# A change to a kernel

A Trainium2 kernel in Tile for eight cores. Each change is traced through the code before it is run; then its result is given, and at the end why.

## The inputs

From the reference program:

~~~python
kernel_name = 'mk_flamingo_gated_d2_seqx_r4_e2530a'
~~~

The reference program's inputs, by name, type and shape, before any split over the cores:

~~~text
x: bfloat16 [8, 112, 256]
ctx_1024: bfloat16 [8, 375, 256]
g_xattn: bfloat16 [2]
g_ffn: bfloat16 [2]
L0_xattn_Wq: bfloat16 [256, 256]
L0_xattn_Wkv: bfloat16 [256, 512]
L0_xattn_Wp: bfloat16 [256, 256]
L0_xattn_bp: bfloat16 [256]
L0_xattn_ln_g: bfloat16 [16]
L0_xattn_ln_b: bfloat16 [16]
L0_ffn_weight: bfloat16 [256, 256]
L0_ffn_aux_weight1: bfloat16 [256, 256]
L0_ffn_aux_weight2: bfloat16 [256, 256]
L0_ffn_bias: bfloat16 [256]
L1_xattn_Wq1: bfloat16 [256, 512]
L1_xattn_Wk1: bfloat16 [256, 512]
L1_xattn_Wv1: bfloat16 [256, 512]
L1_xattn_Wk2: bfloat16 [256, 512]
L1_xattn_Wv2: bfloat16 [256, 512]
L1_xattn_Wo: bfloat16 [512, 256]
L1_xattn_bo: bfloat16 [256]
L1_ffn_gate_w: bfloat16 [8, 256]
L1_ffn_gate_up_proj: bfloat16 [8, 2048, 256]
L1_ffn_down_proj: bfloat16 [8, 256, 1024]
~~~

## The kernel

This version passes the check below. Lines that stand in the diff are not repeated here, as marked.

~~~python
import concourse.bass as bass
from concourse import mybir
BF = mybir.dt.bfloat16
F32 = mybir.dt.float32
A = mybir.ActivationFunctionType
OP = mybir.AluOpType
X = mybir.AxisListType.X
GROUP = [list(range(8))]
EPS = 1e-5
ALL = ("core_a", "core_b", "hbm")
T, C = 112, 375
def input_shard_spec():
    return {
        "x": (ALL, None, None),
        "ctx_1024": (ALL, None, None),
        "L1_ffn_gate_up_proj": (ALL, None, None),
        "L1_ffn_down_proj": (ALL, None, None),
    }
def kernel(tc, ins, outs):
    nc = tc.nc
    out = outs[0]
    with (
        tc.sbuf_pool(name="w", bufs=1) as wp,
        tc.sbuf_pool(name="sb", bufs=1) as sp,
        tc.sbuf_pool(name="rot", bufs=3) as rp,
        tc.psum_pool(name="ps", bufs=1) as pp,
    ):
        n_ps = [0]
        def psum(tag, shape, dt=F32):
            n_ps[0] += 1
            return pp.tile(shape, dt, tag=tag, name=f"{tag}{n_ps[0]}", bufs={"s": 2, "st": 2}.get(tag, 1))
        def sb(name, shape, dt=BF):
            return sp.tile(shape, dt, name=name, tag=name)
        def wload(key, n, eng=nc.sync):
            t = wp.tile([128, ins[key].shape[0] // 128, n], BF, name=key + "_t", tag=key)
            eng.dma_start(out=t[:], in_=ins[key].rearrange("(k p) n -> p k n", p=128))
            return t
        def row(ap):
            return ap.rearrange("(o n) -> o n", o=1)
# ... lines 40 to 119 stand in the diff
            nc.gpsimd.affine_select(
# ... lines 121 to 146 stand in the diff
            for c in range(3):
# ... lines 148 to 233 stand in the diff
                nc.tensor.matmul(
# ... lines 235 to 242 stand in the diff
            s = psum("s", [T, 2, 512])
            for j in range(2):
                r = 32 * (2 * jj + j)
                nc.tensor.matmul(
                    s[:, j, 0:C], QT[r : r + 16, i, :], KT[r : r + 16, i, :], start=True, stop=True, tile_position=(r, 0)
# ... lines 248 to 292 stand in the diff
        nc.vector.tensor_tensor(
# ... lines 294 to 395 stand in the diff
            s = psum("s", [T, 2, 512])
            for j in range(2):
                nc.tensor.matmul(
                    s[:, j, 0:487], QT1[64 * j : 64 * j + 64, i, :], KT1[64 * j : 64 * j + 64, i, 13:500],
                    start=True, stop=True, tile_position=(64 * j, 0),
                )
            m = rp.tile([T, 2], F32, tag="nm", name=f"nm{i}")
# ... lines 403 to 426 stand in the diff
                    nc.tensor.matmul(
                        sts[j][:, c, :], KT1[64 * j : 64 * j + 64, i, c * 125 : (c + 1) * 125],
# ... lines 429 to 434 stand in the diff
                nc.tensor.matmul(
                    st[:, 1:4, :], ones[0:T, 0:125], nm[i][:, j, :].unsqueeze(1).broadcast_to([T, 3, T]),
                    start=False, stop=True, skip_group_check=True,
                )
                p = rp.tile([125, 4, T], BF, tag="p1", name=f"p1_{2*i+j}", bufs=4)
                nc.scalar.activation(p[:], st[:], A.Exp)
                pend.append((2 * i + j, p))
# ... lines 442 to 478 stand in the diff
        nc.vector.tensor_scalar(h3f[:], x3[:], mv3[:, 0:1], rs3[:], op0=OP.subtract, op1=OP.mult)
        h3l = sb("h3l", [T, 256])
        nc.vector.tensor_tensor(h3l[:], h3f[:], h3[:], op=OP.subtract)
        hTl = sb("hTl", [128, 2, T])
        transpose2(hTl[:], h3l[:])
        gwT = sb("gwT", [128, 2, 8])
        p = psum("m", [128, 2, 8], BF)
# ... lines 486 to 491 stand in the diff
        for half in range(2):
            rs = slice(4 * half, 4 * half + 4)
            act = rp.tile([128, 8, 4, T], BF, tag="act", name=f"act{half}", bufs=2)
            acts.append(act)
            for it in range(8):
                gu = psum("s", [128, 2, 512])
                for z in range(2):
                    for k in range(2):
                        nc.tensor.matmul(
                            gu[:, z, 0 : 4 * T].rearrange("p (r t) -> p r t", r=4),
                            guT[:, k, z * 1024 + it * 128 : z * 1024 + (it + 1) * 128], hv[:, k, rs, :],
                            start=(k == 0), stop=(k == 1),
                        )
                sg = rp.tile([128, 4 * T], BF, tag="sg", name=f"sg{half}_{it}")
                nc.scalar.activation(sg[:], gu[:, 0, 0 : 4 * T], A.Silu)
                nc.vector.tensor_tensor(act[:, it].rearrange("p r t -> p (r t)"), gu[:, 1, 0 : 4 * T], sg[:], op=OP.mult)
        for half in range(2):
            for rr in range(4):
                y = psum(("st", "o", "st", "m")[rr], [T, 256])
                for it in range(8):
                    nc.tensor.matmul(y[:], acts[half][:, it, rr, :], dnT[:, it, :], start=(it == 0), stop=(it == 7))
                if rr % 2:
# ... lines 514 to 539 stand in the diff
            inc = cc.remote_dma_broadcast_einops(yrecv[:], ysend[:], remote_sem=recv, rearrange="R P S F -> S P R F")
            cc.wait_inc(recv, inc, acquire=[yrecv[:]])
        yo = psum("st", [T, 256])
        for e in range(8):
            nc.tensor.matmul(yo[:], dgw[:, e, :], yrecv[:, e, :], start=(e == 0), stop=(e == 7))
        fin = sb("fin", [T, 256])
        nc.vector.tensor_tensor(fin[:], yo[:], x3[:], op=OP.add)
        full = sb("full", [T, 8, 256])
        with tc.collective(replica_groups=GROUP, shared_outs=[full[:]], sems=1) as cc:
            (recv,) = cc.sems
            inc = cc.remote_dma_broadcast_einops(full[:], fin[:], remote_sem=recv, repeat="R p f -> S p R f")
            cc.wait_inc(recv, inc, acquire=[full[:]])
        nc.sync.dma_start(out=out[:, :, :].rearrange("r p f -> p r f"), in_=full[:])
~~~

## The check

Each version is built for the chip and then run in the instruction-level simulator with its race detector on. The run must end, and the outputs must be finite and agree with the reference within bounds. A version can fail by a data race, a semaphore race, a deadlock, NaN or inf, wrong values, a read of memory that it has not written, or a refusal by the build. The simulator fills memory that was never written with NaN and refuses most reads of bytes that still belong to an earlier tile. Tile gives a tile its slot at its first write; tiles of one tag take their slots in the order in which the code first writes them, while other ready work may be reordered; a deadlock over slots is found when the kernel is built.

## Change 1, to the kernel above

~~~diff
--- before.py
+++ after.py
@@ -40,80 +40,69 @@
         ctx_t = sb("ctx_t", [125, 3, 256])
         nc.sync.dma_start(out=ctx_t[:], in_=ins["ctx_1024"][0].rearrange("(c p) f -> p c f", p=125))
         x_t = sb("x_t", [T, 256])
-        nc.scalar.dma_start(out=x_t[:], in_=ins["x"][0])
+        nc.sync.dma_start(out=x_t[:], in_=ins["x"][0])
         wkv = wload("L0_xattn_Wkv", 512)
-        wq = wload("L0_xattn_Wq", 256, nc.scalar)
-        wk2 = wload("L1_xattn_Wk2", 512)
+        wq = wload("L0_xattn_Wq", 256)
         gb = sb("gb", [17, 2])
-        nc.gpsimd.memset(gb[:, 0:1], 1.0)
-        nc.gpsimd.memset(gb[:, 1:2], 0.0)
-        nc.sync.dma_start(out=gb[0:16, 0:1], in_=ins["L0_xattn_ln_g"].rearrange("(p o) -> p o", o=1))
-        nc.sync.dma_start(out=gb[0:16, 1:2], in_=ins["L0_xattn_ln_b"].rearrange("(p o) -> p o", o=1))
-        wv2 = wload("L1_xattn_Wv2", 512)
-        gt = sb("gt", [T, 4])
-        nc.sync.dma_start(out=gt[:, 0:2], in_=row(ins["g_xattn"]).broadcast_to([T, 2]))
-        nc.sync.dma_start(out=gt[:, 2:4], in_=row(ins["g_ffn"]).broadcast_to([T, 2]))
+        gbb = sb("gbb", [T, 2, 16])
         fw = wload("L0_ffn_weight", 256)
         fa1 = wload("L0_ffn_aux_weight1", 256)
         fa2 = wload("L0_ffn_aux_weight2", 256)
+        wk2 = wload("L1_xattn_Wk2", 512)
         wpj = wload("L0_xattn_Wp", 256)
         bias = sb("bias", [1, 2, 256])
-        nc.sync.dma_start(out=bias[:, 0, :], in_=row(ins["L0_xattn_bp"]))
-        nc.sync.dma_start(out=bias[:, 1, :], in_=row(ins["L1_xattn_bo"]))
+        gt = sb("gt", [T, 4])
         fbias = sb("fbias", [T, 256])
-        nc.sync.dma_start(out=fbias[:], in_=row(ins["L0_ffn_bias"]).broadcast_to([T, 256]))
-        gw = sb("gw", [8, 256])
-        nc.sync.dma_start(out=gw[:], in_=ins["L1_ffn_gate_w"][:, :])
+        wv2 = wload("L1_xattn_Wv2", 512)
+        wq1 = wload("L1_xattn_Wq1", 512)
+        wk1 = wload("L1_xattn_Wk1", 512)
+        wv1 = wload("L1_xattn_Wv1", 512)
         gun = wp.tile([128, 16, 256], BF, name="gun", tag="gun")
         for z in range(2):
             nc.sync.dma_start(
                 out=gun[:, 8 * z : 8 * z + 8, :],
                 in_=ins["L1_ffn_gate_up_proj"][0, 1024 * z : 1024 * (z + 1), :].rearrange("(i p) h -> p i h", p=128),
             )
-        wq1 = wload("L1_xattn_Wq1", 512)
-        wk1 = wload("L1_xattn_Wk1", 512)
-        wv1 = wload("L1_xattn_Wv1", 512)
         wo = wload("L1_xattn_Wo", 256)
         dnn = wp.tile([128, 2, 1024], BF, name="dnn", tag="dnn")
         nc.sync.dma_start(out=dnn[:], in_=ins["L1_ffn_down_proj"][0].rearrange("(k p) i -> p k i", p=128))
-        epsc = sb("epsc", [128, 1], F32)
-        nc.vector.memset(epsc[:], EPS)
-        warm = sb("warm", [128, 1], F32)
-        nc.scalar.preload_act_table_set("natural_log_exp_and_others")
+        gw = sb("gw", [8, 256])
+        nc.sync.dma_start(out=gw[:], in_=ins["L1_ffn_gate_w"][:, :])
+        order = tc.manual_schedule(
+            engines={mybir.EngineType.PE, mybir.EngineType.Activation, mybir.EngineType.DVE, mybir.EngineType.Pool}
+        )
+        order.__enter__()
         ident = sb("ident", [128, 128])
         nc.gpsimd.memset(ident[:], 0.0)
         nc.gpsimd.affine_select(
             out=ident[:], in_=ident[:], compare_op=OP.not_equal, fill=1.0, base=0,
             pattern=[[-1, 128]], channel_multiplier=1,
         )
+        nc.gpsimd.memset(gb[:, 0:1], 1.0)
+        nc.gpsimd.memset(gb[:, 1:2], 0.0)
+        nc.scalar.preload_act_table_set("natural_log_exp_and_others")
+        nc.scalar.dma_start(out=gb[0:16, 0:1], in_=ins["L0_xattn_ln_g"].rearrange("(p o) -> p o", o=1))
+        nc.scalar.dma_start(out=gb[0:16, 1:2], in_=ins["L0_xattn_ln_b"].rearrange("(p o) -> p o", o=1))
+        nc.scalar.dma_start(out=gbb[:, 0, :], in_=row(ins["L0_xattn_ln_g"]).broadcast_to([T, 16]))
+        nc.scalar.dma_start(out=gbb[:, 1, :], in_=row(ins["L0_xattn_ln_b"]).broadcast_to([T, 16]))
+        epsc = sb("epsc", [128, 1], F32)
+        nc.vector.memset(epsc[:], EPS)
+        warm = sb("warm", [128, 1], F32)
         ones = sb("ones", [128, 128])
-        nc.gpsimd.memset(ones[:], 1.0)
+        nc.vector.memset(ones[:], 1.0)
         q_nat = sb("q_nat", [T, 16, 32])
         nc.vector.memset(q_nat[:], 0.0)
         k_nat = sb("k_nat", [125, 3, 16, 32])
         nc.vector.memset(k_nat[:], 0.0)
-        nc.vector.memset(k_nat[:, :, :, 16:17], 0.25)
+        nc.vector.memset(k_nat[:, :, :, 16:17], 1.0)
         sel = sb("sel", [17, 4, 32])
         nc.gpsimd.memset(sel[:], 0.0)
         nc.gpsimd.affine_select(
             out=sel[:], in_=sel[:], compare_op=OP.not_equal, fill=1.0, base=0,
             pattern=[[0, 4], [-1, 32]], channel_multiplier=1,
         )
-        mhalf = sb("mhalf", [128, 1], F32)
-        nc.gpsimd.memset(mhalf[:], -0.5)
         v0 = sb("v0", [125, 3, 16, 17])
         nc.gpsimd.memset(v0[:, :, :, 16:17], 1.0)
-        onep = sb("onep", [T, 125])
-        nc.gpsimd.memset(onep[:], 1.0)
-        nc.gpsimd.memset(onep[:, 0:13], 0.0)
-        v1 = sb("v1", [125, 4, 8, 65])
-        nc.gpsimd.memset(v1[:, :, :, 64:65], 1.0)
-        nc.gpsimd.affine_select(
-            out=v1[:, 0, :, 64], in_=v1[:, 0, :, 64], compare_op=OP.is_ge, fill=0.0, base=-13,
-            pattern=[[0, 8]], channel_multiplier=1,
-        )
-        hpad = sb("hpad", [128, 2, 125])
-        nc.gpsimd.memset(hpad[:], 0.0)
         cen = sb("cen", [128, 2, 256])
         nc.gpsimd.memset(cen[:], -1.0 / 256)
         for k in range(2):
@@ -121,26 +110,29 @@
                 out=cen[:, k, :], in_=cen[:, k, :], compare_op=OP.not_equal, fill=1.0 - 1.0 / 256, base=128 * k,
                 pattern=[[-1, 256]], channel_multiplier=1,
             )
-        rs1_ins = [None]
-        def ln_stats(src, name, pool_pow):
+        def warm_pe(n):
+            p = psum("m", [128, 128])
+            for _ in range(n):
+                nc.tensor.matmul(p[:], ident[:], ident[:], start=True, stop=True)
+        def ln_stats(src, name, on_act=False):
             st = rp.tile([T, 6], F32, tag="ln_st", name=name + "_st")
             nc.vector.bn_stats(st[:], src)
             mv = rp.tile([T, 2], F32, tag="ln_mv", name=name + "_mv")
             nc.vector.bn_aggr(mv[:], st[:])
             rs = rp.tile([T, 1], F32, tag="ln_rs", name=name + "_rs")
-            ve = rp.tile([T, 1], F32, tag="ln_ve", name=name + "_ve")
-            if pool_pow:
-                nc.vector.tensor_scalar_add(ve[:], mv[:, 1:2], EPS)
-                nc.gpsimd.tensor_tensor(rs[:], ve[:], mhalf[0:T, :], op=OP.pow)
+            if on_act:
+                ve = rp.tile([T, 1], F32, tag="ln_ve", name=name + "_ve")
+                nc.scalar.activation(ve[:], mv[:, 1:2], A.Ln, bias=epsc[0:T, :])
+                nc.scalar.activation(rs[:], ve[:], A.Exp, scale=-0.5)
             else:
-                nc.scalar.activation(ve[:], mv[:, 1:2], A.Ln, bias=epsc[0:T, :])
-                rs1_ins[0] = nc.scalar.activation(rs[:], ve[:], A.Exp, scale=-0.5)
+                nc.gpsimd.tensor_scalar(rs[:], mv[:, 1:2], EPS, -0.5, op0=OP.add, op1=OP.pow)
             return mv, rs
         def transpose2(dst, src, tag="m"):
             p = psum(tag, [128, 2, T], BF)
             for k in range(2):
                 nc.tensor.transpose(p[:, k, :], src[:, k * 128 : (k + 1) * 128], ident[0:T, 0:T])
             nc.vector.tensor_copy(dst, p[:])
+        warm_pe(16)
         ctxT = sb("ctxT", [128, 2, C])
         pt = psum("o", [128, 2, 384], BF)
         for k in range(2):
@@ -148,86 +140,99 @@
                 nc.tensor.transpose(
                     pt[:, k, c * 128 : c * 128 + 125], ctx_t[:, c, k * 128 : (k + 1) * 128], ident[0:125, 0:125]
                 )
+        mvx, rsx = ln_stats(x_t[:], "lnx", True)
         for k in range(2):
             eng = nc.scalar.copy if k else nc.vector.tensor_copy
             eng(
                 ctxT[:, k, :].rearrange("p (c f) -> p c f", c=3),
                 pt[:, k, :].rearrange("p (c f) -> p c f", c=3)[:, :, 0:125],
             )
-        mvx, rsx = ln_stats(x_t[:], "lnx", False)
+        def centred_w(eng, key, src):
+            mu = sb("mu" + key, [128, 2, 16], F32)
+            nc.vector.reduce_sum(mu[:], src[:, :, 0:256].rearrange("p k (h d) -> p k h d", d=16), axis=X)
+            mb = sb("mb" + key, [128, 2, 16])
+            eng.tensor_scalar(mb[:], mu[:], 1.0 / 16, None, op0=OP.mult)
+            wc = sb("wc" + key, [128, 2, 16, 16])
+            eng.tensor_tensor(
+                wc[:], src[:, :, 0:256].rearrange("p k (h d) -> p k h d", d=16),
+                mb[:].unsqueeze(3).broadcast_to([128, 2, 16, 16]), op=OP.subtract,
+            )
+            return wc
+        wkc = centred_w(nc.vector, "k", wkv)
         xn = sb("xn", [T, 256])
         nc.vector.tensor_scalar(xn[:], x_t[:], mvx[:, 0:1], rsx[:], op0=OP.subtract, op1=OP.mult)
+        kp = psum("s", [125, 2, 512])
+        for c in range(3):
+            for k in range(2):
+                nc.tensor.matmul(
+                    kp[:, c // 2, (c % 2) * 256 : (c % 2) * 256 + 256], ctxT[:, k, c * 125 : (c + 1) * 125],
+                    wkc[:, k].rearrange("p h d -> p (h d)"), start=(k == 0), stop=(k == 1),
+                )
         xnT = sb("xnT", [128, 2, T])
         transpose2(xnT[:], xn[:])
-        wmean = {}
-        for key, src in (("k", wkv), ("q", wq)):
-            mu = sb("mu" + key, [128, 2, 16], F32)
-            nc.vector.reduce_sum(mu[:], src[:, :, 0:256].rearrange("p k (h d) -> p k h d", d=16), axis=X)
-            wm = sb("wm" + key, [128, 2, 16, 16])
-            nc.vector.tensor_scalar_mul(wm[:], mu[:].unsqueeze(3).broadcast_to([128, 2, 16, 16]), -1.0 / 16)
-            wmean[key] = wm
-        def head_norm(dst, src_ps, np_, nch, name):
+        wqc = centred_w(nc.gpsimd, "q", wq)
+        def sumsq(src_ps, np_, nch, name):
             sq = sb(name + "_sq", [np_, nch, 256], F32)
             nc.scalar.activation(sq[:], src_ps, A.Square)
             ss = sb(name + "_ss", [np_, nch * 16], F32)
             nc.vector.reduce_sum(ss[:], sq[:].rearrange("p c (h d) -> p (c h) d", d=16), axis=X)
+            return ss
+        def rstd(ss, np_, nch, name):
             ve = sb(name + "_ve", [np_, nch * 16], F32)
             nc.scalar.activation(ve[:], ss[:], A.Ln, bias=epsc[0:np_, :], scale=1.0 / 16)
             rs = sb(name + "_rs", [np_, nch * 16], F32)
             nc.scalar.activation(rs[:], ve[:], A.Exp, scale=-0.5)
+            return rs
+        def head_scale(dst, src_ps, rs, np_, nch):
             for c in range(nch):
                 nc.vector.tensor_tensor(
-                    dst[:, c, :, 0:16],
-                    src_ps[:, c, :].rearrange("p (h d) -> p h d", d=16),
-                    rs[:, c * 16 : (c + 1) * 16].unsqueeze(2).broadcast_to([np_, 16, 16]),
-                    op=OP.mult,
-                )
-        kp = psum("s", [125, 2, 512])
-        def k_ps(c):
-            return kp[:, c // 2, (c % 2) * 256 : (c % 2) * 256 + 256]
-        for c in range(3):
-            lhs = [ctxT[:, k, c * 125 : (c + 1) * 125] for k in range(2)]
-            for k in range(2):
-                nc.tensor.matmul(k_ps(c), lhs[k], wkv[:, k, 0:256], start=(k == 0), stop=False)
-            for k in range(2):
-                nc.tensor.matmul(
-                    k_ps(c), lhs[k], wmean["k"][:, k].rearrange("p h d -> p (h d)"), start=False, stop=(k == 1)
-                )
+                    dst[:, c], src_ps[:, c, :].rearrange("p (h d) -> p h d", d=16),
+                    rs[:, c * 16 : (c + 1) * 16].unsqueeze(2).broadcast_to([np_, 16, 16]), op=OP.mult,
+                )
+        kpa, kpb = kp[:, 0, :].rearrange("p (c f) -> p c f", c=2), kp[:, 1:2, 0:256]
+        ssa = sumsq(kpa, 125, 2, "ka")
+        rsa = rstd(ssa, 125, 2, "ka")
+        ssb = sumsq(kpb, 125, 1, "kb")
+        rsb = rstd(ssb, 125, 1, "kb")
+        head_scale(k_nat[:, 0:2, :, 0:16], kpa, rsa, 125, 2)
+        head_scale(k_nat[:, 2:3, :, 0:16], kpb, rsb, 125, 1)
         qp = psum("st", [T, 1, 256])
         for k in range(2):
-            nc.tensor.matmul(qp[:, 0, :], xnT[:, k, :], wq[:, k, :], start=(k == 0), stop=False)
-        for k in range(2):
             nc.tensor.matmul(
-                qp[:, 0, :], xnT[:, k, :], wmean["q"][:, k].rearrange("p h d -> p (h d)"), start=False, stop=(k == 1)
+                qp[:, 0, :], xnT[:, k, :], wqc[:, k].rearrange("p h d -> p (h d)"), start=(k == 0), stop=(k == 1)
             )
-        head_norm(k_nat[:, 0:2], kp[:, 0, :].rearrange("p (c f) -> p c f", c=2), 125, 2, "ka")
-        head_norm(k_nat[:, 2:3], kp[:, 1:2, 0:256], 125, 1, "kb")
-        head_norm(q_nat[:].rearrange("p (o h) d -> p o h d", o=1), qp[:], T, 1, "q")
-        gbp = psum("o", [128, 2])
+        ssq = sumsq(qp[:], T, 1, "q")
+        rsq = rstd(ssq, T, 1, "q")
+        q_hat = sb("q_hat", [T, 16, 16])
+        head_scale(q_hat[:].unsqueeze(1), qp[:], rsq, T, 1)
+        gb4 = sb("gb4", [T, 2, 16])
+        nc.gpsimd.tensor_scalar(gb4[:], gbb[:], 4.0, None, op0=OP.mult)
+        q_g = sb("q_g", [T, 16, 16])
+        nc.gpsimd.tensor_tensor(q_g[:], q_hat[:], gb4[:, 0, :].unsqueeze(1).broadcast_to([T, 16, 16]), op=OP.mult)
+        nc.gpsimd.tensor_tensor(
+            q_nat[:, :, 0:16], q_g[:], gb4[:, 1, :].unsqueeze(1).broadcast_to([T, 16, 16]), op=OP.add
+        )
+        pre = nc.scalar.preload_act_table_set("exp_and_others")
+        gbp = psum("m", [128, 2])
         nc.tensor.matmul(gbp[:], sel[:].rearrange("p a b -> p (a b)"), gb[:], start=True, stop=True)
         gbk = sb("gbk", [128, 2], F32)
         nc.vector.tensor_copy(gbk[:], gbp[:])
-        gbq = sb("gbq", [128, 2], F32)
-        nc.vector.tensor_scalar_mul(gbq[:], gbp[:], 4.0)
         QT = sb("QT", [128, 4, T])
         QM = sb("QM", [128, 4, T])
         KT = sb("KT", [128, 4, C])
-        def affine(eng, dst, src, g):
-            if eng == "v":
-                nc.vector.tensor_scalar(dst, src, g[:, 0:1], g[:, 1:2], op0=OP.mult, op1=OP.add)
-            else:
-                nc.scalar.activation(dst, src, A.Identity, bias=g[:, 1:2], scale=g[:, 0:1])
-        qt = psum("m", [128, 4, T], BF)
-        for i in range(4):
-            nc.tensor.transpose(qt[:, i, :], q_nat[:, 4 * i : 4 * i + 4, :].rearrange("p h d -> p (h d)"), ident[0:T, 0:T])
-        affine("a", QT[:], qt[:], gbq)
-        for i in range(4):
+        def k_group(i, eng):
             p = psum("st", [128, 3, 128], BF)
             for c in range(3):
                 nc.tensor.transpose(
                     p[:, c, 0:125], k_nat[:, c, 4 * i : 4 * i + 4, :].rearrange("p h d -> p (h d)"), ident[0:125, 0:125]
                 )
-            affine("a" if i % 2 else "v", KT[:, i, :].rearrange("p (c f) -> p c f", c=3), p[:, :, 0:125], gbk)
+            dst, src = KT[:, i, :].rearrange("p (c f) -> p c f", c=3), p[:, :, 0:125]
+            if eng == "v":
+                nc.vector.tensor_scalar(dst, src, gbk[:, 0:1], gbk[:, 1:2], op0=OP.mult, op1=OP.add)
+            else:
+                nc.scalar.activation(dst, src, A.Identity, bias=gbk[:, 1:2], scale=gbk[:, 0:1])
+        def q_group(i):
+            return q_nat[:, 4 * i : 4 * i + 4, :].rearrange("p h d -> p (h d)")
         vp = psum("s", [125, 2, 512])
         for c in range(3):
             for k in range(2):
@@ -235,8 +240,13 @@
                     vp[:, c // 2, (c % 2) * 256 : (c % 2) * 256 + 256], ctxT[:, k, c * 125 : (c + 1) * 125],
                     wkv[:, k, 256:512], start=(k == 0), stop=(k == 1),
                 )
+        k_group(0, "v")
         nc.scalar.copy(v0[:, 0:2, :, 0:16], vp[:, 0, :].rearrange("p (c h d) -> p c h d", c=2, d=16))
         nc.scalar.copy(v0[:, 2, :, 0:16], vp[:, 1, 0:256].rearrange("p (h d) -> p h d", d=16))
+        qt = psum("m", [128, 4, T], BF)
+        for i in range(4):
+            nc.tensor.transpose(qt[:, i, :], q_group(i), ident[0:T, 0:T])
+        nc.vector.tensor_copy(QT[:], qt[:])
         o0 = psum("o", [T, 16, 17])
         def scores0(g):
             i, jj = g // 2, g % 2
@@ -248,45 +258,105 @@
                 )
             nc.vector.tensor_reduce(q_nat[:, 2 * g : 2 * g + 2, 16], s[:, :, 0:C], axis=X, op=OP.max, negate=True)
         pend = []
-        def pv0():
-            h, p = pend.pop(0)
+        def pv0(n):
+            for _ in range(min(n, len(pend))):
+                h, p = pend.pop(0)
+                for c in range(3):
+                    nc.tensor.matmul(o0[:, h, :], p[:, c, :], v0[:, c, h, :], start=(c == 0), stop=(c == 2))
+        def shifted0(h0):
+            sts = [psum("st", [125, 3, T]) for _ in range(2)]
             for c in range(3):
-                nc.tensor.matmul(o0[:, h, :], p[:, c, :], v0[:, c, h, :], start=(c == 0), stop=(c == 2))
-        def shifted0(h):
-            i, r = h // 4, 32 * (h % 4)
-            st = psum("st", [125, 3, T])
-            for c in range(3):
-                nc.tensor.matmul(
-                    st[:, c, :], KT[r : r + 17, i, c * 125 : (c + 1) * 125], QM[r : r + 17, i, :],
-                    start=True, stop=True, tile_position=(r, 0),
-                )
-            p = rp.tile([125, 3, T], BF, tag="p0", name=f"p0_{h}", bufs=4)
-            nc.scalar.activation(p[:], st[:], A.Exp)
-            pend.append((h, p))
-        def k2_fill(i):
-            p = psum("m", [128, C])
-            for k in range(2):
-                nc.tensor.matmul(p[:], wk2[:, k, i * 128 : (i + 1) * 128], ctxT[:, k, :], start=(k == 0), stop=(k == 1))
-            nc.scalar.copy(KT1[:, i, 125:500], p[:])
-        KT1 = sb("KT1", [128, 4, 500])
+                for j in range(2):
+                    i, r = (h0 + j) // 4, 32 * ((h0 + j) % 4)
+                    nc.tensor.matmul(
+                        sts[j][:, c, :], KT[r : r + 17, i, c * 125 : (c + 1) * 125], QM[r : r + 17, i, :],
+                        start=True, stop=True, tile_position=(r, 0),
+                    )
+            for j in range(2):
+                p = rp.tile([125, 3, T], BF, tag="p0", name=f"p0_{h0+j}", bufs=6)
+                nc.scalar.activation(p[:], sts[j][:], A.Exp)
+                pend.append((h0 + j, p))
         scores0(0)
+        k_group(1, "a")
         scores0(1)
+        k_group(2, "a")
         for i in range(4):
             if i < 3:
                 scores0(2 * i + 2)
             p = psum("m", [128, T], BF)
-            nc.tensor.transpose(p[:], q_nat[:, 4 * i : 4 * i + 4, :].rearrange("p h d -> p (h d)"), ident[0:T, 0:T])
-            affine("a", QM[:, i, :], p[:], gbq)
+            nc.tensor.transpose(p[:], q_group(i), ident[0:T, 0:T])
+            nc.scalar.copy(QM[:, i, :], p[:])
+            pv0(2)
             if i < 3:
                 scores0(2 * i + 3)
-            for j in range(4):
-                shifted0(4 * i + j)
-                if len(pend) > 2:
-                    pv0()
-        while pend:
-            pv0()
-        for i in range(4):
-            k2_fill(i)
+            shifted0(4 * i)
+            pv0(2)
+            shifted0(4 * i + 2)
+            if i == 0:
+                k_group(3, "a")
+        pv0(4)
+        guT = wp.tile([128, 2, 2048], BF, name="guT", tag="guT")
+        dnT = wp.tile([128, 8, 256], BF, name="dnT", tag="dnT")
+        def gu_fill(z, q, eng, tag="s"):
+            p = psum(tag, [128, 2, 2, 128], BF)
+            for k in range(2):
+                for i in range(2):
+                    nc.tensor.transpose(p[:, k, i, :], gun[:, 8 * z + 2 * q + i, k * 128 : (k + 1) * 128], ident[:])
+            c0 = z * 1024 + q * 256
+            eng(guT[:, :, c0 : c0 + 256].rearrange("p k (i f) -> p k i f", i=2), p[:])
+        def dn_fill(q, eng, tag="s"):
+            p = psum(tag, [128, 2, 256], BF)
+            for i in range(2):
+                for k in range(2):
+                    nc.tensor.transpose(p[:, i, k * 128 : (k + 1) * 128], dnn[:, k, (2 * q + i) * 128 : (2 * q + i + 1) * 128], ident[:])
+            eng(dnT[:, 2 * q : 2 * q + 2, :], p[:])
+        def k2_fill(i):
+            p = psum("s", [128, C])
+            for k in range(2):
+                nc.tensor.matmul(p[:], wk2[:, k, i * 128 : (i + 1) * 128], ctxT[:, k, :], start=(k == 0), stop=(k == 1))
+            nc.scalar.copy(KT1[:, i, 125:500], p[:])
+        def v2_fill(c):
+            p = psum("s", [125, 512])
+            for k in range(2):
+                nc.tensor.matmul(p[:], ctxT[:, k, c * 125 : (c + 1) * 125], wv2[:, k, :], start=(k == 0), stop=(k == 1))
+            nc.scalar.copy(v1[:, 1 + c, :, 0:64], p[:].rearrange("p (h d) -> p h d", d=64))
+        KT1 = sb("KT1", [128, 4, 500])
+        v1 = sb("v1", [125, 4, 8, 65])
+        nc.gpsimd.memset(v1[:, :, :, 64:65], 1.0)
+        nc.gpsimd.affine_select(
+            out=v1[:, 0, :, 64], in_=v1[:, 0, :, 64], compare_op=OP.is_ge, fill=0.0, base=-13,
+            pattern=[[0, 8]], channel_multiplier=1,
+        )
+        hpad = sb("hpad", [128, 2, 125])
+        nc.gpsimd.memset(hpad[:], 0.0)
+        onep = sb("onep", [T, 125])
+        nc.gpsimd.memset(onep[:], 1.0)
+        nc.gpsimd.memset(onep[:, 0:13], 0.0)
+        ga1T = sb("ga1T", [128, 2, 256])
+        fwT = sb("fwT", [128, 2, 256])
+        a12 = sb("a12", [128, 2, 256])
+        w012 = sb("w012", [128, 2, 256])
+        def fold(step, eng):
+            p = psum("s", [128, 2, 256], BF if step == 0 else F32)
+            for m in range(2):
+                for k in range(2):
+                    ms = slice(m * 128, (m + 1) * 128)
+                    if step == 0:
+                        nc.tensor.transpose(p[:, k, ms], fa1[:, m, k * 128 : (k + 1) * 128], ident[:])
+                    elif step == 1:
+                        nc.tensor.matmul(p[:, m, :], fw[:, k, ms], cen[:, k, :], start=(k == 0), stop=(k == 1))
+                    elif step == 2:
+                        nc.tensor.matmul(p[:, m, :], ga1T[:, k, ms], fa2[:, k, :], start=(k == 0), stop=(k == 1))
+                    else:
+                        nc.tensor.matmul(p[:, m, :], fwT[:, k, ms], a12[:, k, :], start=(k == 0), stop=(k == 1))
+            eng((ga1T, fwT, a12, w012)[step][:], p[:])
+        nc.scalar.dma_start(out=gt[:, 0:2], in_=row(ins["g_xattn"]).broadcast_to([T, 2]))
+        nc.scalar.dma_start(out=gt[:, 2:4], in_=row(ins["g_ffn"]).broadcast_to([T, 2]))
+        nc.scalar.dma_start(out=bias[:, 0, :], in_=row(ins["L0_xattn_bp"]))
+        nc.scalar.dma_start(out=bias[:, 1, :], in_=row(ins["L1_xattn_bo"]))
+        nc.scalar.dma_start(out=fbias[:], in_=row(ins["L0_ffn_bias"]).broadcast_to([T, 256]))
+        tg = sb("tg", [T, 4], F32)
+        nc.scalar.activation(tg[:], gt[:], A.Tanh)
         rc0 = sb("rc0", [T, 16], F32)
         nc.vector.reciprocal(rc0[:], o0[:, :, 16])
         a0 = sb("a0", [T, 256])
@@ -294,102 +364,58 @@
             a0[:].rearrange("p (h d) -> p h d", d=16), o0[:, :, 0:16],
             rc0[:].unsqueeze(2).broadcast_to([T, 16, 16]), op=OP.mult,
         )
-        tg = sb("tg", [T, 4], F32)
-        nc.scalar.activation(tg[:], gt[:], A.Exp, scale=2.0)
-        nc.vector.tensor_scalar_add(tg[:], tg[:], 1.0)
-        nc.vector.reciprocal(tg[:], tg[:])
-        nc.vector.tensor_scalar(tg[:], tg[:], -2.0, 1.0, op0=OP.mult, op1=OP.add)
+        pj = psum("st", [T, 256])
+        nc.tensor.matmul(pj[:], ones[0:1, 0:T], bias[:, 0, :], start=True, stop=False)
+        fold(0, nc.scalar.copy)
+        fold(1, nc.scalar.copy)
         a0T = sb("a0T", [128, 2, T])
         transpose2(a0T[:], a0[:])
-        pj = psum("st", [T, 256])
-        nc.tensor.matmul(pj[:], ones[0:1, 0:T], bias[:, 0, :], start=True, stop=False)
+        fold(2, nc.scalar.copy)
         for k in range(2):
             nc.tensor.matmul(pj[:], a0T[:, k, :], wpj[:, k, :], start=False, stop=(k == 1))
+        fold(3, nc.scalar.copy)
         x1b = sb("x1b", [T, 256])
         nc.vector.scalar_tensor_tensor(x1b[:], pj[:], tg[:, 0:1], x_t[:], op0=OP.mult, op1=OP.add)
         x1 = sb("x1", [T, 256], F32)
         nc.vector.scalar_tensor_tensor(x1[:], pj[:], tg[:, 0:1], x_t[:], op0=OP.mult, op1=OP.add)
-        ga1T = sb("ga1T", [128, 2, 256])
-        p = psum("s", [128, 2, 256], BF)
-        for m in range(2):
-            for k in range(2):
-                nc.tensor.transpose(p[:, k, m * 128 : (m + 1) * 128], fa1[:, m, k * 128 : (k + 1) * 128], ident[:])
-        nc.scalar.copy(ga1T[:], p[:])
-        fwT = sb("fwT", [128, 2, 256])
-        p = psum("s", [128, 2, 256])
-        for m in range(2):
-            for k in range(2):
-                nc.tensor.matmul(p[:, m, :], fw[:, k, m * 128 : (m + 1) * 128], cen[:, k, :], start=(k == 0), stop=(k == 1))
-        nc.scalar.copy(fwT[:], p[:])
-        a12 = sb("a12", [128, 2, 256])
-        p = psum("s", [128, 2, 256])
-        for m in range(2):
-            for k in range(2):
-                nc.tensor.matmul(p[:, m, :], ga1T[:, k, m * 128 : (m + 1) * 128], fa2[:, k, :], start=(k == 0), stop=(k == 1))
-        nc.scalar.copy(a12[:], p[:])
-        w012 = sb("w012", [128, 2, 256])
-        p = psum("s", [128, 2, 256])
-        for m in range(2):
-            for k in range(2):
-                nc.tensor.matmul(p[:, m, :], fwT[:, k, m * 128 : (m + 1) * 128], a12[:, k, :], start=(k == 0), stop=(k == 1))
-        nc.scalar.copy(w012[:], p[:])
+        k2_fill(0)
+        k2_fill(1)
         x1T = sb("x1T", [128, 2, T])
         transpose2(x1T[:], x1b[:])
-        _, rs1 = ln_stats(x1[:], "ln1", False)
-        with tc.issue_after(rs1_ins[0].ins):
-            pre = nc.scalar.preload_act_table_set("exp_and_others")
+        _, rs1 = ln_stats(x1[:], "ln1")
         pf = psum("st", [T, 256])
         for k in range(2):
             nc.tensor.matmul(pf[:], x1T[:, k, :], w012[:, k, :], start=(k == 0), stop=(k == 1))
+        k2_fill(2)
         th = sb("th", [T, 256], F32)
         nc.vector.scalar_tensor_tensor(th[:], pf[:], rs1[:], fbias[:], op0=OP.mult, op1=OP.add)
-        with tc.issue_after(pre.ins):
-            nc.scalar.activation(th[:], th[:], A.Tanh)
+        nc.scalar.activation(th[:], th[:], A.Tanh)
+        k2_fill(3)
         x2 = sb("x2", [T, 256], F32)
         nc.vector.scalar_tensor_tensor(x2[:], th[:], tg[:, 2:3], x1[:], op0=OP.mult, op1=OP.add)
-        mv2, rs2 = ln_stats(x2[:], "ln2", True)
+        mv2, rs2 = ln_stats(x2[:], "ln2")
+        v2_fill(0)
+        v2_fill(1)
+        v2_fill(2)
+        gu_fill(0, 0, nc.vector.tensor_copy)
         h2 = sb("h2", [T, 256])
         nc.vector.tensor_scalar(h2[:], x2[:], mv2[:, 0:1], rs2[:], op0=OP.subtract, op1=OP.mult)
         transpose2(hpad[:, :, 13:125], h2[:])
         QT1 = sb("QT1", [128, 4, T])
-        p = psum("st", [128, 4, T])
+        pq = psum("st", [128, 4, T])
         for i in range(4):
             for k in range(2):
-                nc.tensor.matmul(p[:, i, :], wq1[:, k, i * 128 : (i + 1) * 128], hpad[:, k, 13:125], start=(k == 0), stop=(k == 1))
-        nc.scalar.mul(QT1[:], p[:], 0.125)
-        p = psum("st", [128, 4, 125])
+                nc.tensor.matmul(pq[:, i, :], wq1[:, k, i * 128 : (i + 1) * 128], hpad[:, k, 13:125], start=(k == 0), stop=(k == 1))
+        pk = psum("st", [128, 4, 125])
         for i in range(4):
             for k in range(2):
-                nc.tensor.matmul(p[:, i, :], wk1[:, k, i * 128 : (i + 1) * 128], hpad[:, k, :], start=(k == 0), stop=(k == 1))
-        nc.vector.tensor_copy(KT1[:, :, 0:125], p[:])
+                nc.tensor.matmul(pk[:, i, :], wk1[:, k, i * 128 : (i + 1) * 128], hpad[:, k, :], start=(k == 0), stop=(k == 1))
+        nc.scalar.mul(QT1[:], pq[:], 0.125)
+        nc.vector.tensor_copy(KT1[:, :, 0:125], pk[:])
         p = psum("m", [125, 512])
         for k in range(2):
             nc.tensor.matmul(p[:], hpad[:, k, :], wv1[:, k, :], start=(k == 0), stop=(k == 1))
         nc.scalar.copy(v1[:, 0, :, 0:64], p[:].rearrange("p (h d) -> p h d", d=64))
-        for c in range(3):
-            p = psum("s", [125, 512])
-            for k in range(2):
-                nc.tensor.matmul(p[:], ctxT[:, k, c * 125 : (c + 1) * 125], wv2[:, k, :], start=(k == 0), stop=(k == 1))
-            nc.scalar.copy(v1[:, 1 + c, :, 0:64], p[:].rearrange("p (h d) -> p h d", d=64))
-        guT = wp.tile([128, 2, 2048], BF, name="guT", tag="guT")
-        def gu_fill(z, q, eng):
-            p = psum("s", [128, 2, 2, 128], BF)
-            for k in range(2):
-                for i in range(2):
-                    nc.tensor.transpose(p[:, k, i, :], gun[:, 8 * z + 2 * q + i, k * 128 : (k + 1) * 128], ident[:])
-            c0 = z * 1024 + q * 256
-            eng(guT[:, :, c0 : c0 + 256].rearrange("p k (i f) -> p k i f", i=2), p[:])
-        dnT = wp.tile([128, 8, 256], BF, name="dnT", tag="dnT")
-        def dn_fill(q, eng):
-            p = psum("s", [128, 2, 256], BF)
-            for i in range(2):
-                for k in range(2):
-                    nc.tensor.transpose(p[:, i, k * 128 : (k + 1) * 128], dnn[:, k, (2 * q + i) * 128 : (2 * q + i + 1) * 128], ident[:])
-            eng(dnT[:, 2 * q : 2 * q + 2, :], p[:])
-        for q in range(4):
-            gu_fill(0, q, nc.scalar.copy)
-        for q in range(2):
-            gu_fill(1, q, nc.scalar.copy)
         a1 = sb("a1", [T, 8, 64])
         nm = {}
         def scores1(i):
@@ -403,24 +429,25 @@
             nc.vector.tensor_reduce(m[:], s[:, :, 0:487], axis=X, op=OP.max, negate=True)
             dg = rp.tile([T, 2, T], BF, tag="dg", name=f"dg{i}")
             for j in range(2):
-                nc.gpsimd.tensor_scalar(dg[:, j, :], ident[0:T, 0:T], m[:, j : j + 1], None, op0=OP.mult)
+                nc.vector.tensor_scalar(dg[:, j, :], ident[0:T, 0:T], m[:, j : j + 1], None, op0=OP.mult)
             nm[i] = dg
         o1 = {}
-        def pv1():
-            h, p = pend.pop(0)
-            half = h // 4
-            if half not in o1:
-                o1[half] = psum("o", [T, 4, 65])
-            for c in range(4):
-                nc.tensor.matmul(o1[half][:, h % 4, :], p[:, c, :], v1[:, c, h, :], start=(c == 0), stop=(c == 3))
-            if h % 4 == 3:
-                rc = rp.tile([T, 4], F32, tag="rc1", name=f"rc1_{half}")
-                nc.vector.reciprocal(rc[:], o1[half][:, :, 64])
-                nc.vector.tensor_tensor(
-                    a1[:, 4 * half : 4 * half + 4, :], o1[half][:, :, 0:64],
-                    rc[:].unsqueeze(2).broadcast_to([T, 4, 64]), op=OP.mult,
-                )
-        def shifted1(i):
+        def pv1(n):
+            for _ in range(min(n, len(pend))):
+                h, p = pend.pop(0)
+                half = h // 4
+                if half not in o1:
+                    o1[half] = psum("o", [T, 4, 65])
+                for c in range(4):
+                    nc.tensor.matmul(o1[half][:, h % 4, :], p[:, c, :], v1[:, c, h, :], start=(c == 0), stop=(c == 3))
+                if h % 4 == 3:
+                    rc = rp.tile([T, 4], F32, tag="rc1", name=f"rc1_{half}")
+                    nc.vector.reciprocal(rc[:], o1[half][:, :, 64])
+                    nc.vector.tensor_tensor(
+                        a1[:, 4 * half : 4 * half + 4, :], o1[half][:, :, 0:64],
+                        rc[:].unsqueeze(2).broadcast_to([T, 4, 64]), op=OP.mult,
+                    )
+        def raw1(i):
             sts = [psum("st", [125, 4, T]) for _ in range(2)]
             for c in range(4):
                 for j in range(2):
@@ -429,6 +456,8 @@
                         QT1[64 * j : 64 * j + 64, i, :], start=(c == 0), stop=False, tile_position=(64 * j, 0),
                         skip_group_check=True,
                     )
+            return sts
+        def shift1(i, sts):
             for j in range(2):
                 st = sts[j]
                 nc.tensor.matmul(st[:, 0, :], onep[:], nm[i][:, j, :], start=False, stop=True, skip_group_check=True)
@@ -442,37 +471,45 @@
         scores1(0)
         scores1(1)
         for i in range(4):
-            shifted1(i)
+            sts = raw1(i)
+            pv1(1)
+            shift1(i, sts)
             if i < 2:
                 scores1(i + 2)
-            while len(pend) > 2:
-                pv1()
-        while pend:
-            pv1()
+            pv1(1)
+            gu_fill(0, i, nc.scalar.copy, "m") if i else None
+        silu = nc.scalar.preload_act_table_set("silu_and_others")
+        pv1(2)
         a1T = sb("a1T", [128, 4, T])
         pa = psum("m", [128, 4, T], BF)
+        pj = psum("st", [T, 256])
+        nc.tensor.matmul(pj[:], ones[0:1, 0:T], bias[:, 1, :], start=True, stop=False)
+        gu_fill(1, 0, nc.scalar.copy)
+        gu_fill(1, 1, nc.scalar.copy)
         for i in range(4):
             nc.tensor.transpose(pa[:, i, :], a1[:, 2 * i : 2 * i + 2, :].rearrange("p h d -> p (h d)"), ident[0:T, 0:T])
         nc.vector.tensor_copy(a1T[:], pa[:])
-        pj = psum("st", [T, 256])
-        nc.tensor.matmul(pj[:], ones[0:1, 0:T], bias[:, 1, :], start=True, stop=False)
         for k in range(4):
             nc.tensor.matmul(pj[:], a1T[:, k, :], wo[:, k, :], start=False, stop=(k == 3))
+        gu_fill(1, 2, nc.scalar.copy)
+        gu_fill(1, 3, nc.scalar.copy)
         x3 = sb("x3", [T, 256], F32)
         nc.vector.scalar_tensor_tensor(x3[:], pj[:], tg[:, 1:2], x2[:], op0=OP.mult, op1=OP.add)
-        mv3, rs3 = ln_stats(x3[:], "ln3", True)
+        mv3, rs3 = ln_stats(x3[:], "ln3")
         h3 = sb("h3", [T, 256])
         nc.vector.tensor_scalar(h3[:], x3[:], mv3[:, 0:1], rs3[:], op0=OP.subtract, op1=OP.mult)
         hT = sb("hT", [128, 2, T])
         transpose2(hT[:], h3[:])
+        order.__exit__(None, None, None)
         hall = sb("hall", [128, 8, 2 * T])
         with tc.collective(replica_groups=GROUP, shared_outs=[hall[:]], sems=1) as cc:
             (recv,) = cc.sems
             inc = cc.remote_dma_broadcast_einops(hall[:], hT[:].rearrange("p k t -> p (k t)"), remote_sem=recv, repeat="R p f -> S p R f")
             cc.wait_inc(recv, inc, acquire=[hall[:]])
-        nc.scalar.activation(warm[:], epsc[:], A.Silu)
-        for q in range(2, 4):
-            gu_fill(1, q, nc.vector.tensor_copy)
+        order = tc.manual_schedule(
+            engines={mybir.EngineType.PE, mybir.EngineType.Activation, mybir.EngineType.DVE}
+        )
+        order.__enter__()
         for q in range(4):
             dn_fill(q, nc.vector.tensor_copy if q % 2 else nc.scalar.copy)
         h3f = sb("h3f", [T, 256], F32)
@@ -486,6 +523,26 @@
         for k in range(2):
             nc.tensor.transpose(p[:, k, :], gw[:, k * 128 : (k + 1) * 128], ident[0:8, 0:8])
         nc.vector.tensor_copy(gwT[:], p[:])
+        lg = psum("m", [T, 8])
+        for n, src in enumerate((hT, hTl)):
+            for k in range(2):
+                nc.tensor.matmul(lg[:], src[:, k, :], gwT[:, k, :], start=(n + k == 0), stop=(n + k == 2))
+        m8 = sb("m8", [T, 8], F32)
+        nc.vector.max(m8[:], lg[:])
+        keep = sb("keep", [T, 8], F32)
+        nc.vector.tensor_scalar(keep[:], lg[:], m8[:, 1:2], None, op0=OP.is_ge)
+        nmid = sb("nmid", [T, 1], F32)
+        nc.vector.tensor_scalar(nmid[:], m8[:, 0:1], m8[:, 1:2], -0.5, op0=OP.add, op1=OP.mult)
+        lt = sb("lt", [T, 8], F32)
+        nc.scalar.activation(lt[:], lg[:], A.Tanh, bias=nmid[:])
+        tgh = sb("tgh", [T, 1], F32)
+        nc.vector.tensor_scalar_mul(tgh[:], tg[:, 3:4], 0.5)
+        cw = sb("cw", [T, 8], F32)
+        nc.vector.scalar_tensor_tensor(cw[:], lt[:], 1.0, keep[:], op0=OP.add, op1=OP.mult)
+        nc.vector.tensor_scalar(cw[:], cw[:], tgh[:], None, op0=OP.mult)
+        dgw = sb("dgw", [T, 8, T])
+        for e in range(8):
+            nc.vector.tensor_scalar(dgw[:, e, :], ident[0:T, 0:T], cw[:, e : e + 1], None, op0=OP.mult)
         hv = hall[:].rearrange("p r (k t) -> p k r t", k=2)
         ysend = sb("ysend", [T, 8, 256])
         acts = []
@@ -514,26 +571,7 @@
                     nc.vector.tensor_copy(ysend[:, 4 * half + rr, :], y[:])
                 else:
                     nc.scalar.copy(ysend[:, 4 * half + rr, :], y[:])
-        lg = psum("m", [T, 8])
-        for n, src in enumerate((hT, hTl)):
-            for k in range(2):
-                nc.tensor.matmul(lg[:], src[:, k, :], gwT[:, k, :], start=(n + k == 0), stop=(n + k == 2))
-        m8 = sb("m8", [T, 8], F32)
-        nc.vector.max(m8[:], lg[:])
-        keep = sb("keep", [T, 8], F32)
-        nc.vector.tensor_scalar(keep[:], lg[:], m8[:, 1:2], None, op0=OP.is_ge)
-        nmid = sb("nmid", [T, 1], F32)
-        nc.vector.tensor_scalar(nmid[:], m8[:, 0:1], m8[:, 1:2], -0.5, op0=OP.add, op1=OP.mult)
-        lt = sb("lt", [T, 8], F32)
-        nc.scalar.activation(lt[:], lg[:], A.Tanh, bias=nmid[:])
-        tgh = sb("tgh", [T, 1], F32)
-        nc.vector.tensor_scalar_mul(tgh[:], tg[:, 3:4], 0.5)
-        cw = sb("cw", [T, 8], F32)
-        nc.vector.scalar_tensor_tensor(cw[:], lt[:], 1.0, keep[:], op0=OP.add, op1=OP.mult)
-        nc.vector.tensor_scalar(cw[:], cw[:], tgh[:], None, op0=OP.mult)
-        dgw = sb("dgw", [T, 8, T])
-        for e in range(8):
-            nc.gpsimd.tensor_scalar(dgw[:, e, :], ident[0:T, 0:T], cw[:, e : e + 1], None, op0=OP.mult)
+        order.__exit__(None, None, None)
         yrecv = sb("yrecv", [T, 8, 256])
         with tc.collective(replica_groups=GROUP, shared_outs=[yrecv[:]], sems=1) as cc:
             (recv,) = cc.sems
~~~

### Trace

1. Hunks in order, alterations only.
 - Loads: `x_t` and `wq` move to the sync queue, other loads are reordered; `gbb` [T,2,16] is new; the DMAs of `gb`, `gt`, `bias` and `fbias` move to the scalar queue.
 - `tc.manual_schedule` covers PE, Activation, DVE and Pool up to the first collective, then PE, Activation and DVE up to the second.
 - `k_nat` column 16 becomes 1.0; `mhalf` goes; `onep`, `v1`, `hpad` are written later; `warm_pe` is added on tag `m`.
 - `ln_stats`: one Pool `tensor_scalar` add/pow, or Ln/Exp.
 - `centred_w` replaces `wmean`; `head_norm` is split; Q's affine moves to Pool before the transpose.
 - Layer 0 attention: `k_group`, paired `shifted0`, `p0` with 6 buffers, `pv0(n)`.
 - `fold`, `k2_fill`, `v2_fill`, `gu_fill` are interleaved; `pq`/`pk` overlap on `st`.
 - Layer 1 attention: `raw1`/`shift1`, `pv1(n)`, `dg` on DVE.
 - Router (`lg` to `dgw`) moves ahead of the expert loop.

2. PSUM budget. Tag `s` is [.,2,512] fp32, 2 banks by 2 buffers, so 4; `st` 2; `o` 1; `m` 1. That makes 8 of 8. Shapes: `warm_pe` 512 B, `gu_fill` on `m` 1024 B bf16, `pk` 4*125*4 = 2000 B, `pq` 1792 B. Each fits one bank, and no new tag appears.

3. Do fixed engine orders deadlock over slots? With program order on every engine, a cycle needs a tile first written before the last access, in code order, of the tile whose slot it takes.
 - `m`: `warm_pe` (no reader), `xnT`, `gbp` (copied at once), `qt` (copied before the loop), each loop `p`. Later `pa` is created before `gu_fill(1, 0, ...)`, but those fills use the default `s`. `lg` is read by max, keep and `lt`, all before a `y` tile on `m`.
 - `o`: `pt` is copied before `o0` is written; `o0` is read by `rc0` and `a0` long before `o1[0]`.
 - `s`: `kp` takes one slot, `vp` the other. `scores0(0)` needs `kp` back: its last reader is `head_scale(... kpb ...)`, earlier. `scores0(1)` needs `vp`, whose two scalar copies are earlier.
 
 No cycle in these three tags.

4. Tag `st`, the tightest. `qp` is read by Square and `head_scale` before `k_group(0)`. `shifted0` writes two tiles interleaved, exactly the two slots, and both Exp reads follow before `k_group(3)` or the next pair. `pj` is written first by the bias matmul and finished after `fold(2)`; the intervening tiles are on `s` and `m`. `pq` and `pk` are both live and fill two slots; `pj` and `pf` were read by `x1` and `th` earlier. `raw1` holds two tiles, `pv1` between uses `o`, and `shift1` reads both. The final `pj` comes after the last `shift1`.

5. Does `pend` drain, and do the rotating pools hold? Layer 0, i=0: `pv0(2)` pops none, then heads 0,1 enter, are popped, 2,3 enter. i=1 pops 2,3, and so on; i=3 ends with 14,15, popped by `pv0(4)`. So layer 1 starts empty, with at most 2 of 6 `p0` buffers pending.
 Layer 1: i=0 adds 0,1 and pops 0; i=1 pops 1, adds 2,3, pops 2; i=2 pops 3, which closes `o1[0]`, adds 4,5, pops 4; i=3 pops 5, adds 6,7, pops 6; `pv1(2)` pops 7. All eight heads are done before `a1` is transposed. `dg` has 3 buffers: `scores1(3)` reuses `dg0` after `shift1(0)`, which precedes it in code.

6. Is the layer 0 shift still right? Formerly Q's row 16 was scaled by 4 and K's was 0.25. Now `nc.scalar.copy(QM...)` keeps -max unscaled, `k_nat` has 1.0, and `gb[16]` = (1.0, 0.0) passes it unchanged: the product is -max. Q's other rows become q_hat*4g + 4b through `gb4`, the same as the old `gbq`. Rows 17..31 are zero on both sides. The cost is two more bf16 roundings in `q_g` and `q_nat`; scores, maximum and shift all use the same rounded Q.

7. Is `q_nat` complete when read? The zero memset on DVE precedes Pool's write of 0:16. `qt` transposes follow it. `scores0(g)` writes heads 2g, 2g+1; group i needs g = 2i and 2i+1, emitted before its `QM` transpose (for i=0 before the loop, for i=1 as 2 and 3 in trip 0, for i=3 as 6 and 7 in trip 2). No column is missing.

8. Centring. `wc` = w - mean over 16 columns, [128,2,16,16], so projected heads have zero mean as when the mean was subtracted by extra matmuls. Start and stop are now k=0 and k=1. `kp` c=0 and c=1 share a bank, but group 0 has stopped before group 1's start clears the bits; the Trainium skill's PSUM page says that clearing touches bits, not data.

9. Operand legality. Pool's new inputs are `mu`, `mb`, `wq`, `gbb`, `q_hat`, `q_g` and `mv`, all SBUF, so its missing PSUM access does not bite. `dg` and `dgw` on DVE read SBUF with [T,1] fp32 scalars. All two-input DVE operations start at partition 0. Pool pow existed as `tensor_tensor`; the `tensor_scalar` form with immediates is new, and the Trainium skill does not say it is refused.

10. Row tiles sharing a bank? Could paired `shifted0` collide? j=0 at r=0 writes `sts[0]`, j=1 at r=32 writes `sts[1]`; next pair 64 and 96. Each row tile keeps its own bank, and reuse waits for Exp.

11. Moved reads. `guT`: (0,0) before `h2`, (0,1..3) in trips 1..3, (1,0..3) before `x3`: all 2048 columns. `dnT`: q=0..3 after the collective. `KT1` 125:500 by four `k2_fill`, 0:125 by `pk`. `v1` 1..3 by `v2_fill`, 0 from `wv1`, column 64 by Pool. `fold(2)` reads `ga1T` from `fold(0)`; `fold(3)` reads `fwT` and `a12`. `bias`, `gt`, `fbias` DMAs precede their readers in code. `lg` follows `gwT` and `hTl`. `epsc` is set before the first Ln. `warm` is now never touched, so nothing reads it.

12. Activation tables. Tanh for `tg` and `th` is in the exp set by the skill's ScalarE table of sets. `lt` uses Tanh after the silu preload; the passing code ran Silu without a preload, and the skill says loads are normally inserted where needed, so at most a reload follows.

13. Space: `p0` adds 2*672 B; `q_hat`, `q_g` 512 B each; `gbb`, `gb4` 64 B each. Growth is about 2.5 KB, small.

14. Weighing: no certain fault was found. The riskiest accesses are `pq`/`pk` and the paired `sts`, which fill both `st` slots; they close because every reader of the earlier tenants stands before them in code (`th` reads `pf`, both Exps read `sts`). Residual risk lies in `manual_schedule` itself and the Pool pow form. The forecast is a pass.

Verdict before the run: it passes the check (chance of passing: 77 in 100).

### Result

The version was refused by the build.

~~~text
AssertionError: tensor_scalar on nc.gpsimd: op0=add and op1=pow must each be one of bypass, add, subtract, mult, max, min, is_equal, is_gt, is_ge, is_le, is_lt, the Pool engine's TENSOR_SCALAR op set (neuron-cc: NCC_IXCG966 "Instruction engine check failed (Pool)"; a bit-vector op pair is a Vector-engine-only form there, NCC_IBIR766). not_equal and the bit-vector ops run on nc.vector.tensor_scalar; divide, pow, mod and abs_max on neither engine's tensor_scalar
~~~

## Trying a fix

The message refuses a `tensor_scalar` on `nc.gpsimd` with `op0=add` and `op1=pow`: each operation must be in Pool's TENSOR_SCALAR set, and `add` is in it while `pow` is not. Change 1 set this off in the `else` branch of `ln_stats`, which fused `EPS` and `-0.5` into one instruction. The calls for `ln1`, `ln2` and `ln3` take that branch; `lnx` takes Ln and Exp. The message also excludes `pow` from `nc.vector.tensor_scalar`, so moving the line to DVE is no cure. A repair must add `EPS` first and raise the result by Pool's `tensor_tensor`, which the passing kernel used. That needs `mhalf` again, written before the first use. The other printed Pool `tensor_scalar` calls, for `mb` under `wqc` and for `gb4`, use only `mult`.

~~~diff
--- before.py
+++ after.py
@@ -102,4 +102,6 @@
             pattern=[[0, 4], [-1, 32]], channel_multiplier=1,
         )
+        mhalf = sb("mhalf", [128, 1], F32)
+        nc.gpsimd.memset(mhalf[:], -0.5)
         v0 = sb("v0", [125, 3, 16, 17])
         nc.gpsimd.memset(v0[:, :, :, 16:17], 1.0)
@@ -121,10 +123,11 @@
             nc.vector.bn_aggr(mv[:], st[:])
             rs = rp.tile([T, 1], F32, tag="ln_rs", name=name + "_rs")
+            ve = rp.tile([T, 1], F32, tag="ln_ve", name=name + "_ve")
             if on_act:
-                ve = rp.tile([T, 1], F32, tag="ln_ve", name=name + "_ve")
                 nc.scalar.activation(ve[:], mv[:, 1:2], A.Ln, bias=epsc[0:T, :])
                 nc.scalar.activation(rs[:], ve[:], A.Exp, scale=-0.5)
             else:
-                nc.gpsimd.tensor_scalar(rs[:], mv[:, 1:2], EPS, -0.5, op0=OP.add, op1=OP.pow)
+                nc.vector.tensor_scalar_add(ve[:], mv[:, 1:2], EPS)
+                nc.gpsimd.tensor_tensor(rs[:], ve[:], mhalf[0:T, :], op=OP.pow)
             return mv, rs
         def transpose2(dst, src, tag="m"):
~~~

DVE now adds `EPS` and Pool computes the power in the form that the passing kernel built. `mhalf` is written on Pool before any reader in code order. `ve` is one of three rotating buffers, and each is read before its slot returns, so no slot cycle arises; the two tiles hold one fp32 column each. The build stopped early, so a later refusal, the fixed schedule or the activation tables may still hide a fault. A pass is likelier. Chance of passing: 77 in 100.

The patched version passed the check.

The run confirms that the split form builds and passes; the patched version was not run on a chip. The patch cures the fault for the check: the refused instruction is gone. It gives up the fusion in `ln_stats`, taking back that part of the change alone, and spends a Vector add plus the `mhalf` tile. The words "A repair must add `EPS` first" were too strict: the `on_act` branch of `ln_stats`, Ln and then Exp on the Scalar engine, also computes the value without `pow`. That repair was not run for `ln1`, `ln2` and `ln3`.

## Why change 1 failed

The rule that decides is the one in the message: an engine takes a `tensor_scalar` only if each of its two operations is in the set for that form, whatever the engine accepts in another form. Before the change, the power stood in a Pool `tensor_tensor` with a constant tile as exponent, and the Vector engine did only the add. That pair kept both operations in accepted forms.

On a chip. The build refuses this version, so no program exists and nothing reaches a chip.

The trace in hindsight. Step 9 reached the deciding line and closed it wrongly. It noted that "Pool pow existed as `tensor_tensor`" and that the form with immediates is new, then let it stand. It assumed that an operation accepted in one instruction is accepted in another, and took the lack of a known refusal as permission. The full rule stands in the message. The printed code still gave a strong sign: the old branch spent a constant tile, a Vector add and a Pool `tensor_tensor` on what one `tensor_scalar` would seem to do, and every other Pool `tensor_scalar` printed uses only `OP.mult`.

Step 1 noted the change without weighing it, and step 14 named the form as residual risk but still forecast a pass. The patched version, which splits that form and keeps the rest of the change, passed the check, so the fixed schedule that step 14 also named did not fail there.

Three smaller slips: step 6 counts two more bf16 roundings, but the roundings in `q_g` and `q_nat` stand in for the one that the old affine made in `QT`, and the copy into `QT` is now exact, so the net cost is one. Step 13's list leaves out the new `mbk` and `mbq`, 64 B each, which does not alter its conclusion. Step 9's list of Pool's new inputs leaves out `gb4`, which is in SBUF as well.

To carry over. When a change fuses two instructions into one `tensor_scalar`, or moves an op to another instruction form, check each op against the set that this form allows on that engine; for `pow`, the message says neither Pool's nor Vector's `tensor_scalar` takes it.
